# A change to a kernel

A Trainium2 kernel in raw Bass. Each change is traced through the code before it is run; then its result is given, and at the end why.

## The inputs

From the reference program:

~~~python
kernel_name = 'mk_dlrm_tower_d1_rec_r8_8725f2'
~~~

The reference program's inputs, by name, type and shape:

~~~text
dense_ctx: float32 [1024, 16]
ids: int32 [1024, 32]
tbl_0: float32 [1250, 16]
tbl_1: float32 [1000, 16]
tbl_2: float32 [1000, 16]
tbl_3: float32 [1000, 16]
tbl_4: float32 [125000, 16]
tbl_5: float32 [1250, 16]
tbl_6: float32 [12500, 16]
tbl_7: float32 [1000, 16]
tbl_8: float32 [1000, 16]
tbl_9: float32 [12500, 16]
tbl_10: float32 [1000, 16]
tbl_11: float32 [12500, 16]
tbl_12: float32 [12500, 16]
tbl_13: float32 [12500, 16]
tbl_14: float32 [1000, 16]
tbl_15: float32 [1250, 16]
tbl_16: float32 [1000, 16]
tbl_17: float32 [125000, 16]
tbl_18: float32 [1250, 16]
tbl_19: float32 [1000, 16]
tbl_20: float32 [12500, 16]
tbl_21: float32 [12500, 16]
tbl_22: float32 [12500, 16]
tbl_23: float32 [1250, 16]
tbl_24: float32 [125000, 16]
tbl_25: float32 [1000, 16]
tbl_26: float32 [125000, 16]
tbl_27: float32 [1000, 16]
tbl_28: float32 [12500, 16]
tbl_29: float32 [125000, 16]
tbl_30: float32 [1250, 16]
tbl_31: float32 [1000, 16]
W_top1: float32 [208, 512]
b_top1: float32 [512]
W_top2: float32 [512, 256]
b_top2: float32 [256]
W_top3: float32 [256, 1]
L0_rec_W0: float32 [32, 32, 64]
L0_rec_W1: float32 [32, 64, 64]
L0_rec_W2: float32 [32, 64, 64]
~~~

## The kernel

This version passes the check below.

~~~python
from contextlib import ExitStack
import numpy as np
import concourse.bass as bass
from concourse import mybir
F32 = mybir.dt.float32
I32 = mybir.dt.int32
U32 = mybir.dt.uint32
ALU = mybir.AluOpType
ACT = mybir.ActivationFunctionType
AX_X = mybir.AxisListType.X
P = 128
FIELDS = 32
DIM = 16
BATCH = 1024
MAPS = 64
SAMPLES = 64
COLS = SAMPLES * DIM
HALF = 512
SH = SAMPLES // 2
STREAMS = BATCH // SAMPLES
TB = 2 * SAMPLES
TILES = BATCH // TB
GROUPS = P // FIELDS
GATHERS = SAMPLES // GROUPS
ROWS = 2 * FIELDS
NCH = FIELDS * MAPS // P
BASES = [1, 5, 9, 13, 0, 2, 3, 4, 6, 7, 8, 10, 11, 12, 14, 15]
L0CH = 4
H1, H2 = 512, 256
DENSE = 16
ZD_ROWS = MAPS + DENSE
Y_ROW = 96
ZD_BUFS = 3
ZG_BUFS = 4
DMA_RING = 8192
CHUNKS = {(0, 0): [(4, 0)], (0, 1): [(4, 0), (10, 2)], (0, 2): [(12, 4)],
          (1, 0): [(4, 0)], (1, 1): [(14, 2)], (1, 2): [(4, 1), (8, 3)]}
CHUNKS_AT = {(0, 1): [(14, 2)], (0, 2): [(6, 1), (8, 1)], (1, 1): [(12, 4)], (STREAMS - 1, 2): [(12, 4)]}
ORDER = [(0, 0, 0), (0, 1, 0), (1, 0, 0), (0, 2, 0), (1, 1, 0), (0, 2, 1)]
for _t in range(1, TILES):
    ORDER += [(2 * _t - 1, 2, 0), (2 * _t, 0, 0), (2 * _t - 1, 2, 1), (2 * _t, 1, 0), (2 * _t + 1, 0, 0),
              (2 * _t, 1, 1), (2 * _t + 1, 1, 0), (2 * _t, 2, 0)]
ORDER += [(STREAMS - 1, 2, 0)]
SUMS_AFTER = [5, 5, 4]
GATHERS_FIRST = 24
GATHERS_EARLY = 8
GATHERS_AFTER = {(0, 1, 1): [3, 3], (1, 1, 0): [3, 3], (0, 2, 0): [3, 3, 2, 2], (1, 2, 0): [3], (1, 2, 1): [2, 2, 3]}
GATHERS_AFTER_AT = {(0, 1, 0): [3, 5], (0, 2, 0): [3], (1, 1, 0): [3, 3, 3, 3], (0, 2, 1): [3],
                    (STREAMS - 1, 2, 0): [0, 0, 0, 0]}
def chunks(stream, layer):
    return CHUNKS_AT.get((stream, layer), CHUNKS[stream % 2, layer])
class Plan:
    def __init__(self):
        self.dve, self.pool, self.merged = [], [], []
        nd = ng = 0
        for stream, layer, part in ORDER:
            parts = chunks(stream, layer)
            first = sum(map(sum, parts[:part]))
            split = first + parts[part][0]
            n = split + parts[part][1]
            dve = [("dve", nd + i, j, min(2, split - j)) for i, j in enumerate(range(first, split, 2))]
            pool = [("pool", ng + i, j, 1) for i, j in enumerate(range(split, n))]
            merged, taken = [], 0
            for i, item in enumerate(dve):
                merged.append(item)
                while taken < len(pool) and (taken + 1) * len(dve) <= (i + 1) * (len(pool) + 1):
                    merged.append(pool[taken])
                    taken += 1
            self.dve.append(dve)
            self.pool.append(pool)
            self.merged.append(merged + pool[taken:])
            nd += len(dve)
            ng += len(pool)
PLAN = Plan()
def last_part(q):
    stream, layer, part = ORDER[q]
    return part == len(chunks(stream, layer)) - 1
def end_of(stream, layer):
    return ORDER.index((stream, layer, len(chunks(stream, layer)) - 1))
def phases_to(stream, layer):
    return sum(last_part(q) for q in range(end_of(stream, layer) + 1))
def phase_before(stream, layer):
    if layer > 0:
        return stream, layer - 1
    return (stream - 2, 2) if stream > 1 else None
def sums_at():
    items = [(q, x) for q in range(len(ORDER)) for x in range(len(PLAN.dve[q]))]
    at = {}
    for q, (_, layer, _) in enumerate(ORDER):
        if last_part(q):
            i = items.index((q, len(PLAN.dve[q]) - 1)) + SUMS_AFTER[layer]
            at[q] = items[i] if i < len(items) else None
    return at
def evacuations(stream, layer):
    return sum(last_part(q) and ORDER[q][1] < 2 for q in range(end_of(stream, layer) + 1))
def build_cin_tower(nc, ids, dense_t, tables, w0a, w0b, w12, wtop1, btop1, wtop2, btop2, wtop3, eye, out):
    with ExitStack() as ctx:
        def sb(name, shape, dt=F32):
            return ctx.enter_context(nc.sbuf_tensor(name, shape, dt))
        def psum(name, shape):
            return ctx.enter_context(nc.psum_tensor(name, shape, F32))
        def sem(name):
            return ctx.enter_context(nc.semaphore(name))
        rolled = sb("rolled", [P, 2, NCH, COLS])
        zd = sb("zd", [P, ZD_BUFS, 2, COLS])
        zg = sb("zg", [P, ZG_BUFS, COLS])
        xk_sb = sb("xk_sb", [P, 2, COLS])
        base = sb("base", [P, COLS])
        relu_ab = sb("relu_ab", [P, 2, HALF])
        emb = sb("emb", [P, 2, GATHERS * DIM])
        ids_sb = sb("ids_sb", [P, 1 + STREAMS * GATHERS], I32)
        index = sb("index", [P, STREAMS * GATHERS], I32)
        w0 = sb("w0", [P, L0CH + 1, MAPS])
        w12_sb = sb("w12_sb", [P, 2, NCH, MAPS])
        wt1a = sb("wt1a", [P, H1])
        wt1b = sb("wt1b", [ZD_ROWS, H1])
        wt2 = sb("wt2", [P, H1 // P, H2])
        wt3 = sb("wt3", [P, H2 // P])
        bt1 = sb("bt1", [P, H1 // P])
        bt2 = sb("bt2", [P, H2 // P])
        eye_sb = sb("eye_sb", [P, P])
        zpart = sb("zpart", [P, 2, 3, 2, SH])
        z01 = sb("z01", [P, TB])
        z2d_y = sb("z2d_y", [P, BATCH])
        h1 = sb("h1", [P, H1 // P, TB])
        h2 = sb("h2", [P, H2 // P, TB])
        z2d, y_sb = z2d_y[0:ZD_ROWS, :], z2d_y[Y_ROW:Y_ROW + 1, :]
        w0rev = zg[:, 0, 0:L0CH * MAPS].rearrange("p (j k) -> p j k", k=MAPS)
        acc = psum("acc", [P, 2, HALF])
        xk_ps = psum("xk_ps", [P, 2, COLS])
        stage = psum("stage", [P, HALF])
        mlp = psum("mlp", [P, HALF])
        scratch = nc.dram_tensor("x0_scratch", [STREAMS, ROWS, COLS], F32, kind="Internal").ap()
        first_ids_in = sem("first_ids_in")
        later_ids_in = sem("later_ids_in")
        first_index = sem("first_index")
        later_index = sem("later_index")
        w0_in = sem("w0_in")
        w0_ready = sem("w0_ready")
        const_in = sem("const_in")
        const_count = 16 * 10
        gathered = [sem("gathered_a"), sem("gathered_b")]
        scratch_in = [sem("scratch_a_in"), sem("scratch_b_in")]
        base_in = sem("base_in")
        rolled_in = [[sem(f"rolled_{'ab'[s]}{j}_in") for j in range(NCH)] for s in range(2)]
        base_ps = sem("base_ps")
        squares_ready = sem("squares_ready")
        zd_ready = sem("zd_ready")
        zd_used = sem("zd_used")
        zg_ready = sem("zg_ready")
        zg_used = sem("zg_used")
        xk_ps_ready = sem("xk_ps_ready")
        xk_sb_ready = sem("xk_sb_ready")
        relu_ready = sem("relu_ready")
        reduced = sem("reduced")
        zsum_done = sem("zsum_done")
        zsum_sb = sem("zsum_sb")
        h1_done = sem("h1_done")
        h1_sb = sem("h1_sb")
        h2_done = sem("h2_done")
        h2_sb = sem("h2_sb")
        y_done = sem("y_done")
        y_ready = sem("y_ready")
        last_z01_done = sem("last_z01_done")
        last_z01_sb = sem("last_z01_sb")
        last_z2_done = sem("last_z2_done")
        last_z2_sb = sem("last_z2_sb")
        last_h1_done = sem("last_h1_done")
        last_h1_sb = sem("last_h1_sb")
        last_h2_done = sem("last_h2_done")
        last_h2_sb = sem("last_h2_sb")
        out_done = sem("out_done")
        block = ctx.enter_context(nc.Block())
        def repeated(x, w):
            return bass.AP(x.tensor, x.offset, [x.ap[0], [0, w], x.ap[-1]])
        def by_half(x):
            return x.rearrange("p (s h b) -> p s h b", s=2, h=2)
        last_h1_bank = [xk_ps[:, 0, 0:TB], xk_ps[:, 0, HALF:HALF + TB], stage[:, 0:TB], acc[:, 0, 0:TB]]
        last_h2_bank = [mlp[:, 0:TB], acc[:, 1, 0:TB]]
        last_y_bank = xk_ps[0:1, 0, 0:TB]
        @block.sync
        def _(sp):
            def store_scratch(i):
                sp.wait_ge(gathered[i % 2], 16 * GATHERS * (i // 2 + 1))
                for copy in range(2):
                    sp.dma_start(scratch[i, copy * FIELDS:(copy + 1) * FIELDS, :].rearrange(
                        "f (g c) -> (f g) c", g=GROUPS), emb[:, i % 2, :]).then_inc(scratch_in[i % 2], 16)
            def rows_from(first, i, step):
                return bass.AP(scratch.tensor, scratch.offset + (i * ROWS + first) * COLS,
                               [[COLS, FIELDS], [step * COLS, GROUPS], [1, COLS]])
            def load_stream(i):
                s = i % 2
                sp.wait_ge(scratch_in[s], 32 * (i // 2 + 1))
                if i > 0:
                    sp.wait_ge(base_ps, 2 * i)
                    sp.wait_ge(squares_ready, i)
                sp.dma_start(base[:, :], rows_from(0, i, 0)).then_inc(base_in, 16)
                user = (i - 2, 2) if i > 1 else (i, 1)
                for who, n, first, w in [x for q in range(len(ORDER)) if ORDER[q][:2] == user
                                         for x in PLAN.merged[q]]:
                    if i > 1:
                        sp.wait_ge(zd_ready if who == "dve" else zg_ready, n + 1)
                    for j in range(first, first + w):
                        sp.dma_start(rolled[:, s, j, :], rows_from(BASES[j], i, 1)).then_inc(rolled_in[s][j], 16)
            sp.dma_start(ids_sb[:, 0:1 + GATHERS], ids[:, 0:1 + GATHERS]).then_inc(first_ids_in, 16)
            sp.dma_start(ids_sb[:, 1 + GATHERS:], ids[:, 1 + GATHERS:]).then_inc(later_ids_in, 16)
            sp.dma_start(w0[:, :, :], w0a).then_inc(w0_in, 16)
            sp.dma_start(w0rev, w0b).then_inc(w0_in, 16)
            sp.dma_start(w12_sb[:, 0, :, :], w12[0]).then_inc(const_in, 16)
            sp.dma_start(w12_sb[:, 1, :, :], w12[1]).then_inc(const_in, 16)
            sp.dma_start(eye_sb[:, :], eye).then_inc(const_in, 16)
            sp.dma_start(wt1a[:, :], wtop1[0:P, :]).then_inc(const_in, 16)
            sp.dma_start(wt1b[:, :], wtop1[P:P + ZD_ROWS, :]).then_inc(const_in, 16)
            sp.dma_start(wt2[:, :, :], wtop2.rearrange("(c p) n -> p c n", p=P)).then_inc(const_in, 16)
            sp.dma_start(wt3[:, :], wtop3).then_inc(const_in, 16)
            sp.dma_start(bt1[:, :], btop1).then_inc(const_in, 16)
            sp.dma_start(bt2[:, :], btop2).then_inc(const_in, 16)
            sp.dma_start(z2d[MAPS:ZD_ROWS, :], dense_t).then_inc(const_in, 16)
            for i in range(STREAMS):
                store_scratch(i)
                load_stream(i)
            sp.wait_ge(y_ready, TILES)
            sp.dma_start(out.rearrange("b o -> o b"), y_sb[:, :]).then_inc(out_done, 16)
            sp.wait_ge(out_done, 16)
        @block.gpsimd
        def _(pool):
            def gather(g):
                i, c = g // GATHERS, g % GATHERS
                if c == 0:
                    if i == 1:
                        pool.wait_ge(later_index, 1)
                    if i > 1:
                        pool.wait_ge(scratch_in[i % 2], 32 * (i // 2))
                pool.indirect_dma_start(emb[:, i % 2, c * DIM:(c + 1) * DIM], None, tables,
                                        bass.IndirectOffsetOnAxis(index[:, g:g + 1].bitcast(U32), 0)
                                        ).then_inc(gathered[i % 2], 16)
            def product(q, n, j):
                stream, layer, _ = ORDER[q]
                s = stream % 2
                if n >= ZG_BUFS:
                    pool.wait_ge(zg_used, n - ZG_BUFS + 1)
                if layer == 1:
                    pool.wait_ge(rolled_in[s][j], 16 * (stream // 2 + 1))
                nc.gpsimd.tensor_tensor(zg[:, n % ZG_BUFS, :], rolled[:, s, j, :], xk_sb[:, s, :],
                                        ALU.mult).then_inc(zg_ready, 1)
            total = STREAMS * GATHERS
            pool.wait_ge(first_index, 1)
            done = 0
            def gathers(n):
                nonlocal done
                for g in range(done, min(total, done + n)):
                    gather(g)
                    done = g + 1
            gathers(GATHERS_FIRST)
            pool.wait_ge(zd_ready, len(PLAN.dve[0]))
            gathers(GATHERS_EARLY)
            for q, (stream, layer, part) in enumerate(ORDER):
                if PLAN.pool[q]:
                    pool.wait_ge(xk_sb_ready, 4 * evacuations(*phase_before(stream, layer)))
                for x, (_, n, j, _) in enumerate(PLAN.pool[q]):
                    product(q, n, j)
                    gathers(GATHERS_AFTER_AT.get(ORDER[q], GATHERS_AFTER.get((stream % 2, layer, part)))[x])
        @block.vector
        def _(dve):
            dve.wait_ge(first_ids_in, 16)
            nc.vector.tensor_tensor(index[:, 0:GATHERS], ids_sb[:, 1:1 + GATHERS],
                                    ids_sb[:, 0:1].to_broadcast([P, GATHERS]), ALU.add).then_inc(first_index, 1)
            dve.wait_ge(later_ids_in, 16)
            nc.vector.tensor_tensor(index[:, GATHERS:], ids_sb[:, 1 + GATHERS:],
                                    ids_sb[:, 0:1].to_broadcast([P, (STREAMS - 1) * GATHERS]),
                                    ALU.add).then_inc(later_index, 1)
            dve.wait_ge(w0_in, 32)
            nc.vector.tensor_tensor(w0[:, 0:L0CH, :], w0[:, 0:L0CH, :], w0rev,
                                    ALU.add).then_inc(w0_ready, 1)
            def reduce_d(q):
                stream, layer, _ = ORDER[q]
                s, t = stream % 2, stream // 2
                if layer == 0 and s == 0 and t > 1:
                    dve.wait_ge(zsum_done, t - 1)
                dve.wait_ge(relu_ready, phases_to(stream, layer))
                nc.vector.tensor_reduce(zpart[:, t % 2, layer, s, :],
                                        relu_ab[:, s, :].rearrange("p (b d) -> p b d", d=DIM),
                                        AX_X, ALU.add).then_inc(reduced, 1)
            sums = sums_at()
            for q, (stream, layer, _) in enumerate(ORDER):
                s = stream % 2
                if layer == 0:
                    dve.wait_ge(base_ps, 2 * (stream + 1))
                else:
                    dve.wait_ge(xk_ps_ready, 4 * evacuations(*phase_before(stream, layer)))
                for x, (_, n, j, w) in enumerate(PLAN.dve[q]):
                    if n >= ZD_BUFS:
                        dve.wait_ge(zd_used, n - ZD_BUFS + 1)
                    for c in range(j, j + w):
                        if layer == 0 or (layer == 1 and c >= L0CH):
                            dve.wait_ge(rolled_in[s][c], 16 * (stream // 2 + 1))
                    nc.vector.tensor_tensor(zd[:, n % ZD_BUFS, 0:w, :], rolled[:, s, j:j + w, :],
                                            repeated(xk_ps[:, s, :], w), ALU.mult).then_inc(zd_ready, 1)
                    for r in sums:
                        if sums[r] == (q, x):
                            reduce_d(r)
            for r in sums:
                if sums[r] is None:
                    reduce_d(r)
        @block.scalar
        def _(act):
            def base_to_ps(i):
                s = i % 2
                if i > 1:
                    act.wait_ge(zd_ready, PLAN.dve[end_of(i - 2, 2)][-1][1] + 1)
                act.wait_ge(base_in, 16 * (i + 1))
                for h in range(2):
                    nc.scalar.copy(xk_ps[:, s, h * HALF:(h + 1) * HALF],
                                   base[:, h * HALF:(h + 1) * HALF]).then_inc(base_ps, 1)
            def squares(i):
                nc.scalar.activation(xk_sb[:, i % 2, :], base[:, :], ACT.Square).then_inc(squares_ready, 1)
            def evacuate(stream, layer):
                s = stream % 2
                who, n, _, _ = PLAN.merged[end_of(stream, layer)][-1]
                act.wait_ge(zd_used if who == "dve" else zg_used, n + 1)
                if layer < 2:
                    for dst, ready in ((xk_ps, xk_ps_ready), (xk_sb, xk_sb_ready)):
                        for h in range(2):
                            for copy in range(2):
                                nc.scalar.activation(
                                    dst[copy * MAPS:(copy + 1) * MAPS, s, h * HALF:(h + 1) * HALF],
                                    acc[h * MAPS:(h + 1) * MAPS, s, :], ACT.Relu).then_inc(ready, 1)
                before = phase_before(stream, layer)
                if before is not None:
                    act.wait_ge(reduced, phases_to(*before))
                nc.scalar.activation(relu_ab[:, s, :], acc[:, s, :], ACT.Relu).then_inc(relu_ready, 1)
            def zsum_to_sb(m):
                act.wait_ge(zsum_done, m + 1)
                nc.scalar.copy(z01[:, :], mlp[:, 0:TB]).then_inc(zsum_sb, 1)
                nc.scalar.copy(z2d[0:MAPS, m * TB:(m + 1) * TB], mlp[0:MAPS, TB:2 * TB]).then_inc(zsum_sb, 1)
            def h1_to_sb(m):
                act.wait_ge(h1_done, m + 1)
                for c in range(H1 // P):
                    nc.scalar.activation(h1[:, c, :], mlp[:, c * TB:(c + 1) * TB], ACT.Relu,
                                         bias=bt1[:, c:c + 1]).then_inc(h1_sb, 1)
            def h2_to_sb(m):
                act.wait_ge(h2_done, m + 1)
                for c in range(H2 // P):
                    nc.scalar.activation(h2[:, c, :], mlp[:, c * TB:(c + 1) * TB], ACT.Relu,
                                         bias=bt2[:, c:c + 1]).then_inc(h2_sb, 1)
            def y_to_sb(m):
                act.wait_ge(y_done, m + 1)
                nc.scalar.copy(y_sb[:, m * TB:(m + 1) * TB], mlp[0:1, 0:TB]).then_inc(y_ready, 1)
            base_to_ps(0)
            squares(0)
            evacuate(0, 0)
            base_to_ps(1)
            evacuate(0, 1)
            squares(1)
            evacuate(1, 0)
            evacuate(1, 1)
            act.wait_ge(const_in, const_count)
            for t in range(1, TILES):
                a, b, m = 2 * t, 2 * t + 1, t - 1
                base_to_ps(a)
                evacuate(a - 2, 2)
                squares(a)
                evacuate(a, 0)
                base_to_ps(b)
                evacuate(b - 2, 2)
                squares(b)
                evacuate(b, 0)
                zsum_to_sb(m)
                evacuate(a, 1)
                h1_to_sb(m)
                evacuate(b, 1)
                h2_to_sb(m)
                y_to_sb(m)
            evacuate(STREAMS - 2, 2)
            evacuate(STREAMS - 1, 2)
            act.wait_ge(last_z01_done, 1)
            nc.scalar.copy(z01[:, :], stage[:, 0:TB]).then_inc(last_z01_sb, 1)
            m = TILES - 1
            act.wait_ge(last_z2_done, 1)
            nc.scalar.copy(z2d[0:MAPS, m * TB:], mlp[0:MAPS, TB:2 * TB]).then_inc(last_z2_sb, 1)
            for c in range(H1 // P):
                act.wait_ge(last_h1_done, c + 1)
                nc.scalar.activation(h1[:, c, :], last_h1_bank[c], ACT.Relu, bias=bt1[:, c:c + 1]
                                     ).then_inc(last_h1_sb, 1)
            for c in range(H2 // P):
                act.wait_ge(last_h2_done, c + 1)
                nc.scalar.activation(h2[:, c, :], last_h2_bank[c], ACT.Relu, bias=bt2[:, c:c + 1]
                                     ).then_inc(last_h2_sb, 1)
            act.wait_ge(y_done, TILES)
            nc.scalar.copy(y_sb[:, m * TB:], last_y_bank).then_inc(y_ready, 1)
        @block.tensor
        def _(pe):
            def phase(q, **between):
                stream, layer, part = ORDER[q]
                s = stream % 2
                merged = PLAN.merged[q]
                before = phase_before(stream, layer)
                if before is not None and part == 0:
                    pe.wait_ge(relu_ready, phases_to(*before))
                for i, (who, n, j, w) in enumerate(merged):
                    pe.wait_ge(zd_ready if who == "dve" else zg_ready, n + 1)
                    for c in range(w):
                        weights = w0[:, j + c, :] if layer == 0 else w12_sb[:, layer - 1, j + c, :]
                        z = zd[:, n % ZD_BUFS, c, :] if who == "dve" else zg[:, n % ZG_BUFS, :]
                        for h in range(2):
                            end = nc.tensor.matmul(acc[h * MAPS:(h + 1) * MAPS, s, :], weights,
                                                   z[:, h * HALF:(h + 1) * HALF],
                                                   start=(j + c == 0),
                                                   stop=(i == len(merged) - 1 and c == w - 1
                                                         and last_part(q)))
                    end.then_inc(zd_used if who == "dve" else zg_used, 1)
                    if layer == 0 and i == 0:
                        pe.wait_ge(squares_ready, stream + 1)
                        for h in range(2):
                            nc.tensor.matmul(acc[h * MAPS:(h + 1) * MAPS, s, :], w0[:, L0CH, :],
                                             xk_sb[:, s, h * HALF:(h + 1) * HALF], start=False, stop=False)
                    if "early" in between and i == 0:
                        between["early"]()
                    if "late" in between and i == len(merged) * 2 // 3:
                        between["late"]()
            def half_sums(m, dst, layer):
                for h in range(2):
                    end = nc.tensor.matmul(by_half(dst)[:, :, h, :], eye_sb[:, h * MAPS:(h + 1) * MAPS],
                                           zpart[:, m % 2, layer, :, :], start=True, stop=True)
                return end
            def zsum(m):
                pe.wait_ge(reduced, phases_to(2 * m + 1, 2))
                if m > 0:
                    pe.wait_ge(y_ready, m)
                half_sums(m, mlp[0:MAPS, 0:TB], 0)
                half_sums(m, mlp[MAPS:P, 0:TB], 1)
                half_sums(m, mlp[0:MAPS, TB:2 * TB], 2).then_inc(zsum_done, 1)
            def mlp1(m):
                pe.wait_ge(zsum_sb, 2 * (m + 1))
                for c in range(H1 // P):
                    dst = mlp[:, c * TB:(c + 1) * TB]
                    nc.tensor.matmul(dst, wt1a[:, c * P:(c + 1) * P], z01[:, :], start=True, stop=False)
                    end = nc.tensor.matmul(dst, wt1b[:, c * P:(c + 1) * P], z2d[:, m * TB:(m + 1) * TB],
                                           start=False, stop=True)
                end.then_inc(h1_done, 1)
            def mlp2(m):
                pe.wait_ge(h1_sb, 4 * (m + 1))
                for c in range(H2 // P):
                    for k in range(H1 // P):
                        end = nc.tensor.matmul(mlp[:, c * TB:(c + 1) * TB], wt2[:, k, c * P:(c + 1) * P],
                                               h1[:, k, :], start=(k == 0), stop=(k == H1 // P - 1))
                end.then_inc(h2_done, 1)
            def mlp3(m):
                pe.wait_ge(h2_sb, 2 * (m + 1))
                for k in range(H2 // P):
                    end = nc.tensor.matmul(mlp[0:1, 0:TB], wt3[:, k:k + 1], h2[:, k, :],
                                           start=(k == 0), stop=(k == H2 // P - 1))
                end.then_inc(y_done, 1)
            pe.wait_ge(w0_ready, 1)
            pe.wait_ge(const_in, const_count)
            def last_sums():
                pe.wait_ge(reduced, phases_to(STREAMS - 1, 1))
                half_sums(TILES - 1, stage[0:MAPS, 0:TB], 0)
                half_sums(TILES - 1, stage[MAPS:P, 0:TB], 1).then_inc(last_z01_done, 1)
            for q in range(6):
                phase(q)
            for m in range(TILES - 1):
                q = 6 + 8 * m
                for x in range(5):
                    phase(q + x)
                phase(q + 5, late=lambda: zsum(m))
                phase(q + 6, late=lambda: mlp1(m))
                phase(q + 7, early=lambda: mlp2(m), late=lambda: mlp3(m))
            phase(len(ORDER) - 1, late=last_sums)
            m = TILES - 1
            pe.wait_ge(last_z01_sb, 1)
            pe.wait_ge(relu_ready, phases_to(STREAMS - 2, 2))
            for c in range(H1 // P):
                nc.tensor.matmul(last_h1_bank[c], wt1a[:, c * P:(c + 1) * P], z01[:, :], start=True, stop=False)
            pe.wait_ge(y_ready, m)
            pe.wait_ge(reduced, phases_to(STREAMS - 1, 2))
            half_sums(m, mlp[0:MAPS, TB:2 * TB], 2).then_inc(last_z2_done, 1)
            pe.wait_ge(last_z2_sb, 1)
            for c in range(H1 // P):
                nc.tensor.matmul(last_h1_bank[c], wt1b[:, c * P:(c + 1) * P], z2d[:, m * TB:],
                                 start=False, stop=True).then_inc(last_h1_done, 1)
            for k in range(H1 // P):
                pe.wait_ge(last_h1_sb, k + 1)
                for c in range(H2 // P):
                    end = nc.tensor.matmul(last_h2_bank[c], wt2[:, k, c * P:(c + 1) * P], h1[:, k, :],
                                           start=(k == 0), stop=(k == H1 // P - 1))
                    if k == H1 // P - 1:
                        end.then_inc(last_h2_done, 1)
            for k in range(H2 // P):
                pe.wait_ge(last_h2_sb, k + 1)
                end = nc.tensor.matmul(last_y_bank, wt3[:, k:k + 1], h2[:, k, :],
                                       start=(k == 0), stop=(k == H2 // P - 1))
            end.then_inc(y_done, 1)
def layout(inputs):
    p = np.arange(P)
    base = np.array(BASES)
    m = (base[:, None] + p[None, :] % 4 + p[None, :] // 4) % FIELDS
    h = np.broadcast_to(p % MAPS, m.shape)
    w12 = np.stack([np.asarray(inputs[f"L0_rec_W{n}"])[m, h].transpose(1, 0, 2) for n in (1, 2)])
    W0 = np.asarray(inputs["L0_rec_W0"])
    h0 = np.broadcast_to(p // 4, m.shape)
    w0a = np.zeros((P, L0CH + 1, MAPS), np.float32)
    w0a[:, 0:L0CH] = W0[m, h0].transpose(1, 0, 2)[:, 0:L0CH]
    w0a[0:P:4, L0CH] = W0[np.arange(FIELDS), np.arange(FIELDS)]
    w0b = np.array(W0[h0, m].transpose(1, 0, 2)[:, 0:L0CH])
    w0b[3:P:4, L0CH - 1] = 0.0
    tables = [np.asarray(inputs[f"tbl_{f}"]) for f in range(FIELDS)]
    first = np.concatenate([[0], np.cumsum([len(x) for x in tables])[:-1]]).astype(np.int32)
    ids = np.asarray(inputs["ids"]).reshape(STREAMS, GROUPS, GATHERS, FIELDS).transpose(3, 1, 0, 2)
    ids = np.concatenate([np.repeat(first, GROUPS)[:, None], ids.reshape(P, STREAMS * GATHERS)], axis=1)
    return {
        "ids": ids.astype(np.int32),
        "dense_t": np.asarray(inputs["dense_ctx"]).T,
        "tables": np.concatenate(tables),
        "w0a": w0a, "w0b": w0b, "w12": w12,
        "wtop1": np.asarray(inputs["W_top1"]), "btop1": np.asarray(inputs["b_top1"]).reshape(-1, P).T,
        "wtop2": np.asarray(inputs["W_top2"]), "btop2": np.asarray(inputs["b_top2"]).reshape(-1, P).T,
        "wtop3": np.asarray(inputs["W_top3"]).reshape(-1, P).T,
        "eye": np.eye(P, dtype=np.float32),
    }
def kernel(**inputs):
    from concourse import bacc
    from concourse.bass_utils import run_bass_kernel_spmd
    arrays = {f"{k}_in": np.ascontiguousarray(v) for k, v in layout(inputs).items()}
    nc = bacc.Bacc("TRN2", target_bir_lowering=False, num_devices=1,
                   dynamic_dma_scratch_size=DMA_RING)
    aps = {k[:-3]: nc.dram_tensor(k, v.shape, mybir.dt.from_np(v.dtype), kind="ExternalInput").ap()
           for k, v in arrays.items()}
    out = nc.dram_tensor("y_out", (BATCH, 1), F32, kind="ExternalOutput").ap()
    build_cin_tower(nc, out=out, **aps)
    r = run_bass_kernel_spmd(nc, [arrays], core_ids=[0])
    return r.results[0]["y_out"]
~~~

## The check

Each version is built for the chip and then run in the instruction-level simulator with its race detector on. The run must end, and the outputs must be finite and agree with the reference within bounds. A version can fail by a data race, a semaphore race, a deadlock, NaN or inf, wrong values, a read of memory that it has not written, or a refusal by the build. The simulator fills memory that was never written with NaN and refuses most reads of bytes that still belong to an earlier tile.

## Change 1, to the kernel above

~~~diff
--- before.py
+++ after.py
@@ -35,7 +35,7 @@
 DMA_RING = 8192
 CHUNKS = {(0, 0): [(4, 0)], (0, 1): [(4, 0), (10, 2)], (0, 2): [(12, 4)],
           (1, 0): [(4, 0)], (1, 1): [(14, 2)], (1, 2): [(4, 1), (8, 3)]}
-CHUNKS_AT = {(0, 1): [(14, 2)], (0, 2): [(6, 1), (8, 1)], (1, 1): [(12, 4)], (STREAMS - 1, 2): [(12, 4)]}
+CHUNKS_AT = {(0, 1): [(14, 2)], (0, 2): [(6, 1), (8, 1)], (STREAMS - 1, 2): [(12, 4)]}
 ORDER = [(0, 0, 0), (0, 1, 0), (1, 0, 0), (0, 2, 0), (1, 1, 0), (0, 2, 1)]
 for _t in range(1, TILES):
     ORDER += [(2 * _t - 1, 2, 0), (2 * _t, 0, 0), (2 * _t - 1, 2, 1), (2 * _t, 1, 0), (2 * _t + 1, 0, 0),
@@ -45,8 +45,9 @@
 GATHERS_FIRST = 24
 GATHERS_EARLY = 8
 GATHERS_AFTER = {(0, 1, 1): [3, 3], (1, 1, 0): [3, 3], (0, 2, 0): [3, 3, 2, 2], (1, 2, 0): [3], (1, 2, 1): [2, 2, 3]}
-GATHERS_AFTER_AT = {(0, 1, 0): [3, 5], (0, 2, 0): [3], (1, 1, 0): [3, 3, 3, 3], (0, 2, 1): [3],
+GATHERS_AFTER_AT = {(0, 1, 0): [4, 6], (0, 2, 0): [3], (1, 1, 0): [3, 4], (0, 2, 1): [4],
                     (STREAMS - 1, 2, 0): [0, 0, 0, 0]}
+GATHERS_MORE = {(2 * t, 1, 1): 3 for t in range(1, 6)}
 def chunks(stream, layer):
     return CHUNKS_AT.get((stream, layer), CHUNKS[stream % 2, layer])
 class Plan:
@@ -260,6 +261,7 @@
                 for x, (_, n, j, _) in enumerate(PLAN.pool[q]):
                     product(q, n, j)
                     gathers(GATHERS_AFTER_AT.get(ORDER[q], GATHERS_AFTER.get((stream % 2, layer, part)))[x])
+                gathers(GATHERS_MORE.get(ORDER[q], 0))
         @block.vector
         def _(dve):
             dve.wait_ge(first_ids_in, 16)
@@ -350,8 +352,8 @@
             squares(0)
             evacuate(0, 0)
             base_to_ps(1)
+            squares(1)
             evacuate(0, 1)
-            squares(1)
             evacuate(1, 0)
             evacuate(1, 1)
             act.wait_ge(const_in, const_count)
@@ -366,11 +368,11 @@
                 squares(b)
                 evacuate(b, 0)
                 zsum_to_sb(m)
+                h1_to_sb(m)
                 evacuate(a, 1)
-                h1_to_sb(m)
-                evacuate(b, 1)
                 h2_to_sb(m)
                 y_to_sb(m)
+                evacuate(b, 1)
             evacuate(STREAMS - 2, 2)
             evacuate(STREAMS - 1, 2)
             act.wait_ge(last_z01_done, 1)
@@ -390,7 +392,7 @@
             nc.scalar.copy(y_sb[:, m * TB:], last_y_bank).then_inc(y_ready, 1)
         @block.tensor
         def _(pe):
-            def phase(q, **between):
+            def phase(q, between={}):
                 stream, layer, part = ORDER[q]
                 s = stream % 2
                 merged = PLAN.merged[q]
@@ -414,10 +416,8 @@
                         for h in range(2):
                             nc.tensor.matmul(acc[h * MAPS:(h + 1) * MAPS, s, :], w0[:, L0CH, :],
                                              xk_sb[:, s, h * HALF:(h + 1) * HALF], start=False, stop=False)
-                    if "early" in between and i == 0:
-                        between["early"]()
-                    if "late" in between and i == len(merged) * 2 // 3:
-                        between["late"]()
+                    if i in between:
+                        between[i]()
             def half_sums(m, dst, layer):
                 for h in range(2):
                     end = nc.tensor.matmul(by_half(dst)[:, :, h, :], eye_sb[:, h * MAPS:(h + 1) * MAPS],
@@ -463,10 +463,10 @@
                 q = 6 + 8 * m
                 for x in range(5):
                     phase(q + x)
-                phase(q + 5, late=lambda: zsum(m))
-                phase(q + 6, late=lambda: mlp1(m))
-                phase(q + 7, early=lambda: mlp2(m), late=lambda: mlp3(m))
-            phase(len(ORDER) - 1, late=last_sums)
+                phase(q + 5, {0: lambda: zsum(m), 4: lambda: mlp1(m)})
+                phase(q + 6, {2: lambda: mlp2(m), 6: lambda: mlp3(m)})
+                phase(q + 7)
+            phase(len(ORDER) - 1, {6: last_sums})
             m = TILES - 1
             pe.wait_ge(last_z01_sb, 1)
             pe.wait_ge(relu_ready, phases_to(STREAMS - 2, 2))
~~~

### Trace

1. The hunks, in order.
 - `CHUNKS_AT` loses `(1, 1)`, so stream 1 layer 1 falls to `(14, 2)`. This touches zd and zg numbering, load order and `sums_at`.
 - The `GATHERS_AFTER_AT` lists change, and `GATHERS_MORE` adds 3 gathers after `(2t,1,1)` for t=1..5. Both touch emb, `gathered` and `scratch_in`.
 - On ScalarE, `squares(1)` moves before `evacuate(0, 1)`.
 - In the ScalarE loop, `h1_to_sb` moves before `evacuate(a, 1)`, and `evacuate(b, 1)` moves after `y_to_sb`.
 - On TensorE, `between` becomes a dict keyed by item index. zsum and mlp1 sit in q+5 at 0 and 4, mlp2 and mlp3 in q+6 at 2 and 6, and last_sums at 6.

2. Chunk and list lengths. 14+2 = 16 chunks for stream 1. Its two pool items match `[3, 4]`. `(0,1,0)` has 2 pool items and `[4, 6]`; `(0,2,0)` and `(0,2,1)` have 1 each with `[3]` and `[4]`. No list is indexed past its end. The DVE items are j=0,2,..,12 and the pool items 14 and 15, so `load_stream(1)` loads all sixteen j once.

3. Are the DVE sums still in phase order? DVE items: (0,0) 0-1, (0,1) 2-8, (1,0) 9-10, (0,2,0) 11-13, (1,1) 14-20, (0,2,1) 21-24, (1,2,0) 25-26, (2,0) 27-28, (1,2,1) 29-32, (2,1,0) 33-34, (3,0) 35-36, (2,1,1) 37-41, (3,1) 42-48, (2,2) 49-54. The sums follow items 6, 13, 15, 25, 28, 33, 36, 41, 46, 53, 58 for (0,0), (0,1), (1,0), (1,1), (0,2), (2,0), (1,2), (3,0), (2,1), (3,1), (2,2). That is the order in which phases end, so `reduced` counts what `phases_to` expects.

4. Merged order of (1,1): seven dve, two pool, giving d d d p d d p d d. The last is dve, and `evacuate(1,1)` waits `zd_used` for it. Matmuls complete in program order (the Trainium skill, TensorE page), so this count also covers the pool items. `start` falls on j=0, which is first.

5. Gathers: can one wait on a store that waits on Pool itself? The first gather of stream i needs `store_scratch(i-2)`, which follows `load_stream(i-3)` on SP. That needs base and squares of streams up to i-4 and the products of (i-5,2). Counts: 32 at the start; 36, 42 in (0,1); 45; 48, 52 in (1,1); 56; then 59, 61, 63, 66 in (1,2). Gather 32 needs store 0, gather 48 store 1, gather 64 store 2 behind load 1, which needs only stream 0.

6. Middle trips: t=1 gives 69, 72, 75, 78, 81, then 84, 87, 89, 91. Gather 80 (stream 5) needs load 2, hence the products of (0,2), already issued. t=3 reaches 142 then 145 through `GATHERS_MORE`; gather 144 is stream 9 and needs load 6: base 5 and products (4,2), both earlier. t=4 has gather 176 in (8,1,1), needing load 8: streams up to 7 and (6,2). t=5 has gather 208 in (10,1,1), needing load 10: base up to 9 and (8,2). t=6 has gather 240 in (11,2,1), needing load 12: base 11 and (10,2). All lie behind the issuing point, with no cycle.

7. Are gathers late anywhere? Stream 2 completes at 48 in (1,1,0), before (2,0). Stream 3 completes within (1,2,1), whose products need nothing of stream 3. Stream 4 completes at 81 in (3,1,0). Stream 5 reaches 96 in (3,2,1), before Pool needs (4,1). The total is capped at 256 and is reached in t=6, before (15,0). Good.

8. emb overwrite: the c==0 wait on `scratch_in` 32*(i//2) covers both stores of stream i-2, and gathers of i+2 cannot start before stream i was stored. `gathered` can therefore be met only by the full count, as the DMA page's rule on shared semaphores demands.

9. `squares(1)` early: base is loaded, since `base_to_ps(1)` waited `base_in` 32. It writes `xk_sb[:, 1, :]`, which nobody has read; TensorE reads it after `squares_ready` 2, and `evacuate(1, 0)` rewrites it only after (1,0)'s second item, behind those reads. SP's next base load waits for squares too.

10. Loop, TensorE against ScalarE. Does zsum at item 0 of q+5 wait on something later? It needs `reduced` through (2m+1,2). For m=0 that sum follows item 36, the last product of (3,0), before item 37. Its relu needs `evacuate(b-2, 2)`, earlier on ScalarE. No cycle.

11. mlp1 at item 4 of q+5 (merged d d p d d p d, seven items) waits `zsum_sb`. ScalarE reaches `zsum_to_sb` after `evacuate(b, 0)`, which needs only q+4 and the sum after item 36. Then `h1_done` frees `h1_to_sb`, and `evacuate(a, 1)` waits for the end of q+5, which TensorE reaches after mlp1.

12. Here `evacuate(b, 1)` stands behind h2 and y. mlp2 at item 2 of q+6 waits `h1_sb`; mlp3 at item 6 of nine waits `h2_sb`. DVE's sum after item 46 waits for relu of (2,1), given by `evacuate(a, 1)` before `h2_to_sb`. So items 47 and 48 are not blocked by `y_to_sb`, and then q+6 ends. q+7 needs relu of (a,1) and (a,1)'s xk copies, both earlier.

13. Relu order on ScalarE remains (a-2,2), (a,0), (b-2,2), (b,0), (a,1), (b,1), so `relu_ready`, `xk_ps_ready` and `xk_sb_ready` keep their meaning.

14. The mlp bank: zsum waits `y_ready` m, mlp1 waits `zsum_sb`, mlp2 `h1_sb`, mlp3 `h2_sb`. Every ScalarE read and the next TensorE write are ordered, as the PSUM page's bank rule needs. Its start flags clear only mlp's bank, not acc. z01, h1 and h2 are overwritten only after ScalarE has seen `h1_done`, `h2_done` and `y_done` of the previous m.

15. zpart: the layer 0 sum for t waits `zsum_done` t-1, met by the previous trip. The lambdas run inside the same m, so binding is right. The last phase has 10 items and 10*2//3 = 6, the same place as before.

16. Stream 1 layer 2 reads on DVE of j=14,15, whose arrival Pool alone awaited in layer 1: zg_ready, TensorE, ScalarE and `xk_ps_ready` carry that order.

17. Forecast: nothing found fails. The riskiest new dependency is ScalarE waiting for `h1_done` before `evacuate(a, 1)`; it closes because mlp1 is at item 4 and needs only `zsum_sb`, while (b-2,2)'s sum lies before q+5.

Verdict before the run: it passes the check (chance of passing: 93 in 100).

### Result

The version passed the check. It also gave the right result on a Trainium2 chip.

## Why change 1 passed

A near version deadlocked:

~~~text
DeadlockException: Deadlock detected!
simulate(): machine quiescent with 14 timeline(s) still parked — deadlock:
  Core 0: ACT is stuck at I-3064 (TensorCopy, kernel.py:379): last_z01_done (Sem162) is 0 and must be >= 1. Nothing found on this core adds to it.
  Core 0: SP is stuck at I-572 (DMACopy, kernel.py:224): y_ready (Sem161) is 7 and must be >= 8. ACT I-3080 (TensorCopy, kernel.py:392) would add 1, but comes 8 instructions after I-3064, where
~~~

From that version to this one:

~~~diff
--- before.py
+++ after.py
@@ -467,5 +467,5 @@
                 phase(q + 6, {2: lambda: mlp2(m), 6: lambda: mlp3(m)})
                 phase(q + 7)
-            phase(len(ORDER) - 1, {10: last_sums})
+            phase(len(ORDER) - 1, {6: last_sums})
             m = TILES - 1
             pe.wait_ge(last_z01_sb, 1)
~~~

The easiest break is the new hook rule `if i in between: between[i]()`. A key that equals no item index drops its call without any error. The last phase, `(STREAMS - 1, 2, 0)`, has chunks `(12, 4)`: six DVE items and four Pool items, so `i` runs 0 to 9. `phase(len(ORDER) - 1, {6: last_sums})` therefore fires. Keys 0 and 4 lie inside the seven items of q+5, and keys 2 and 6 inside the nine of q+6.

The near version differs only in `{10: last_sums}`. Index 10 does not exist, so `last_sums` is never called and its `.then_inc(last_z01_done, 1)` is never issued. The message says exactly that: ACT waits for `last_z01_done`, which is 0, and "Nothing found on this core adds to it". SP then waits with `y_ready` at 7, because the eighth increment stands behind ACT's stuck copy. TensorE is likely parked at `pe.wait_ge(last_z01_sb, 1)`.

At key 6 the call's own wait also ends. The sum of (15, 1) comes five DVE items after that phase, inside the six of (14, 2), before the last phase begins. The deciding rule comes from the code, and the message confirms it.

The trace in hindsight. The forecast was right. Step 15 decided the case the near run exposes: it counts ten items in the last phase and finds 6, the same place as before. Steps 11 and 12 give seven and nine items, which cover keys 4, 2 and 6, and with step 10 they close the waits between ScalarE, TensorE and DVE. Step 16 is false on its indices, without effect on the verdict: with chunks (4, 1) and (8, 3), stream 1 layer 2 gives DVE j=0..3 and 5..12, and j=14 and 15 go to Pool, which itself awaited them in layer 1. The DVE read whose arrival only Pool awaited is j=14 in stream 0 layer 2, and the chain named in step 16 orders it. The recount agrees on DVE items 0 to 54, the sum positions, the merged orders, and gather counts 32 through 91 and at 145, 177, 209 and 241. The passing result settles the doubt of step 17 about `h1_done` before `evacuate(a, 1)`, and the gather waits of steps 5 and 6. No step rested on left-out lines.

To carry over. When callbacks move from a computed position to a dict of literal item indices, count each phase's merged items and check that every key lies below that count. A missed key silently removes the increments that later waits need.
